# A change to a kernel

A Trainium2 kernel in raw Bass. Each change is traced through the code before it is run; then its result is given, and at the end why.

## The inputs

From the reference program:

~~~python
kernel_name = 'mk_seq_preln_d2_jaxref_r8_32ae03'
~~~

The reference program's inputs, by name, type and shape:

~~~text
L0_attn_x: float32 [8, 256, 256]
L0_attn_W: float32 [256, 256]
L0_attn_g1: float32 [16]
L0_attn_g2: float32 [16]
L0_attn_g3: float32 [16]
L0_ffn_gate_w: float32 [4, 256]
L0_ffn_w1: float32 [4, 512, 256]
L0_ffn_w3: float32 [4, 512, 256]
L0_ffn_w2: float32 [4, 256, 512]
L0_ffn_sw1: float32 [256, 256]
L0_ffn_sw3: float32 [256, 256]
L0_ffn_sw2: float32 [256, 256]
L1_attn_Wk: float32 [256, 256]
L1_attn_Wv: float32 [256, 256]
L1_attn_Wr: float32 [256, 256]
L1_attn_Wo: float32 [256, 256]
L1_attn_tm_k: float32 [1, 1, 256]
L1_attn_tm_v: float32 [1, 1, 256]
L1_attn_tm_r: float32 [1, 1, 256]
L1_attn_time_decay: float32 [256]
L1_attn_time_first: float32 [256]
L1_attn_ln_g: float32 [256]
L1_attn_ln_b: float32 [256]
L1_ffn_gate_w: float32 [8, 256]
L1_ffn_gate_b: float32 [8]
L1_ffn_w1: float32 [8, 512, 256]
L1_ffn_b1: float32 [8, 512]
L1_ffn_w2: float32 [8, 256, 256]
L1_ffn_b2: float32 [8, 256]
~~~

## The kernel

This version passes the check below. Parts that the changes do not touch are left out, as marked.

~~~python
from contextlib import ExitStack, contextmanager
import numpy as np
import concourse.bass as bass
from concourse import mybir
ALU = mybir.AluOpType
ACT = mybir.ActivationFunctionType
F32 = mybir.dt.float32
F32R = mybir.dt.float32r
AX_X = mybir.AxisListType.X
P = 128
B, T, D = 8, 256, 256
TOK = B * T
NT = TOK // P
KB = D // P
S = T // P
NH, DH = 16, 16
NP = NH // 2
LN_EPS = 1e-5
RMS_EPS = 1.1920928955078125e-07
def f32(ap):
    return ap.bitcast(F32)
def at_least(eng, semaphore, value):
    if not (isinstance(value, int) and value <= 0):
        eng.wait_ge(semaphore, value)
def upto(value, most):
    return min(value, most) if isinstance(value, int) else value
def split_product(pe, out, lhs, rhs, k_blocks):
    steps = [(a, c, k) for k in range(k_blocks) for a, c in ((0, 0), (0, 1), (1, 0))]
    for n, (a, c, k) in enumerate(steps):
        last = pe.matmul(out, lhs(a, k), rhs(c, k), start=(n == 0), stop=(n == len(steps) - 1))
    return last
def aggregate(dve, m, aggr_done):
    for t in range(NT):
        last = dve.bn_aggr(m.mv[:, t, :], m.bn6[:, t, :])
# ... lines 35 to 40 left out
    sb = lambda name, shape, dt=F32: ctx.enter_context(nc.sbuf_tensor(name, shape, dt))
    m.x_res = sb("x_res", [P, NT, D])
    m.ident = sb("ident", [P, P])
    m.bn6 = sb("bn6", [P, NT, 6])
    m.mv = sb("mv", [P, NT, 2])
    m.var_eps = sb("var_eps", [P, NT])
    m.rstd = sb("rstd", [P, NT])
# ... lines 48 to 56 left out
    m.banks = ctx.enter_context(nc.psum_tensor("banks", [P, 8, 512], F32))
# ... lines 58 to 64 left out
    x_here, id_zero, id_ready, half_ready, bn_done, aggr_done, eps_done, rstd_done = (
        nc.alloc_semaphore(n) for n in
        ("x_here", "id_zero", "id_ready", "half_ready", "bn_done", "aggr_done", "eps_done", "rstd_done"))
# ... lines 68 to 71 left out
        for half in range(2):
# ... lines 73 to 98 left out
        for name, to in (("count_up", m.count_up), ("group_starts", m.group_starts), ("token", m.token),
                         ("neg_row", m.neg_row), ("f0", m.expert_less["f0"]), ("f1", m.expert_less["f1"])):
# ... lines 101 to 115 left out
    sb = lambda name, shape, dt=F32: ctx.enter_context(nc.sbuf_tensor(f"a_{name}", shape, dt))
    sem = lambda name: nc.alloc_semaphore(f"a_{name}")
    w_stage, wt = sb("w_stage", [P, KB, D]), sb("wt", [P, KB, D])
# ... lines 119 to 125 left out
    sixteenth, mean_of = sb("sixteenth", [P, 8]), sb("mean_of", [P, 8])
    xn = sb("xn", [P, S, D])
    xt, wt_x, sq = sb("xt", [P, KB, T]), sb("wt_x", [P, KB, T]), sb("sq", [P, KB, T])
    ms_eps, rr, rr_wide = sb("ms_eps", [P, S * NH]), sb("rr", [P, S * NH]), sb("rr_wide", [P, S * NH, DH])
    ut, qt = sb("ut", [P, 2, KB, T]), sb("qt", [P, 2, 2, KB, T])
    vv, vs = sb("vv", [P, 2, S * NH, 2, DH]), sb("vs", [P, 2, S * NH, 2, DH])
# ... lines 132 to 141 left out
     eps_done, rstd_done, row_done, mean_done, w_ready) = (
# ... lines 143 to 150 left out
    scores = m.banks[:, 4:8, :].rearrange("p i (s t) -> p i s t", s=S)
    by_head = lambda tile, z: tile[:, z].rearrange("p (s k i e) r d -> p k e s i r d", s=S, k=KB, i=QH)
    def schedule(w):
        for step in (w.norm, w.turn_x, w.copy_x, w.heads, w.copy_w, w.mean_sq, w.root):
            step(0)
        for step in (w.norm, w.turn_x, w.copy_x, w.heads):
            step(1)
        for step in (w.spread, w.scale_u, w.make_q):
# ... lines 159 to 161 left out
        for step in (w.turn_u, w.take_v):
            step(0)
        for step in (w.copy_w, w.mean_sq, w.root):
# ... lines 165 to 212 left out
        last = NQ * B - 1
        for step in (w.take_out, w.rows, w.collect):
            step(last)
        for step in (w.turn_y, w.copy_y, w.project, w.add):
# ... lines 217 to 227 left out
        def norm(self, b): pass
# ... lines 229 to 234 left out
        def spread(self, b): pass
# ... lines 236 to 243 left out
        def ratio(self, n): pass
# ... lines 245 to 250 left out
        def project(self, b): pass
        def add(self, b): pass
# ... lines 253 to 286 left out
            def spread(self, b):
                pe.wait_ge(rr_ready, b + 1)
                at_least(pe, v_ready, b)
                at_least(pe, x1_done, b - 2)
                for k in range(KB):
                    for s in range(S):
                        at = s * NH + k * NH // KB
                        last = pe.matmul(own[:, k * T + s * P:k * T + (s + 1) * P],
                                         rr_wide[:, at:at + NH // KB, :].rearrange("p h d -> p (h d)"),
                                         m.ident[:], start=True, stop=True)
                last.then_inc(rr_in, 1)
# ... lines 298 to 355 left out
            def project(self, b):
                pe.wait_ge(yt_ready, b + 1)
                for s in range(S):
                    for k in range(KB):
                        last = pe.matmul(own[:, s * D:(s + 1) * D], yt[:, k, s * P:(s + 1) * P], w_g3[:, k, :],
                                         start=(k == 0), stop=(k == KB - 1))
                last.then_inc(proj_in, 1)
# ... lines 363 to 427 left out
            def norm(self, b):
                at_least(dve, xt_in, b)
                for s in range(S):
                    t = S * b + s
                    last = dve.tensor_scalar(xn[:, s, :], m.x_res[:, t, :], m.mv[:, t, 0:1],
                                             m.rstd[:, t:t + 1], ALU.subtract, ALU.mult)
                last.then_inc(xn_ready, 1)
# ... lines 435 to 490 left out
            def add(self, b):
                dve.wait_ge(proj_in, b + 1)
                two = m.x_res[:, S * b:S * b + S, :]
                dve.tensor_tensor(two, two, own.rearrange("p (s c) -> p s c", s=S), ALU.add).then_inc(x1_done, 1)
                dve.wait_ge(x1_done, b + 1)
                for t in range(S * b, S * b + S):
                    last = dve.bn_stats(m.bn6[:, t, :], m.x_res[:, t, :])
                last.then_inc(bn_done, 1)
        steps = [0]
        def then(ins):
            steps[0] += 1
            ins.then_inc(prep, 1)
            dve.wait_ge(prep, steps[0])
# ... lines 504 to 516 left out
        then(dve.scalar_tensor_tensor(out=gq_of[:, 1:2], in0=odd_f[:], scalar=1.0 / DH, in1=gq_col[:],
                                      op0=ALU.mult, op1=ALU.mult))
# ... lines 519 to 529 left out
        class Pool(Work):
            def root(self, b):
                pool.wait_ge(ms_ready, b + 1)
                pool.tensor_tensor(rr[:], ms_eps[:], m.neg_half[:, 0:S * NH], ALU.pow).then_inc(rr_found, 1)
                pool.wait_ge(rr_found, b + 1)
                at_least(pool, rr_in, b)
                pool.tensor_copy(rr_wide[:], rr[:].unsqueeze(2).broadcast_to([P, S * NH, DH])).then_inc(rr_ready, 1)
# ... lines 537 to 560 left out
    sb = lambda name, shape, dt=F32: ctx.enter_context(nc.sbuf_tensor(f"{v.tag}_{name}", shape, dt))
# ... lines 562 to 576 left out
def router_phase(nc, m, A, v, k, ctx):
    E, HS = v.experts, 256
    HSB = HS // P
    sb = lambda name, shape, dt=F32: ctx.enter_context(nc.sbuf_tensor(f"{v.tag}r_{name}", shape, dt))
    sem = lambda name: nc.alloc_semaphore(f"{v.tag}r_{name}")
    xn = sb("xn", [P, 2, S, D])
    xt_hi, xt_lo = sb("xt_hi", [P, 2, KB, S * P], F32R), sb("xt_lo", [P, 2, KB, S * P], F32R)
# ... lines 584 to 593 left out
        th, s1, h = (sb(n, [P, 2, HSB * S * P]) for n in ("th", "s1", "h"))
# ... lines 595 to 598 left out
     th_done, s1_done, h_done, hh_done, hl_done, down_done, added, hi_done, lo_done, gate_done, bias_done) = (
# ... lines 600 to 614 left out
        def slot(c, z, half):
            at = c if isinstance(c, int) else 1
            if v.shared and at > 0:
                w.second_h(c - 1, 1 - z)
            if at < C - 2:
                w.norm(c + 2, z, half + 1)
            if at < C - 1:
                w.turn(c + 1, 1 - z)
            w.products(c, z)
            if v.shared and at > 0:
                w.down(c - 1, 1 - z)
            w.weights(c, z, half)
# ... lines 627 to 640 left out
        def norm(self, c, z, half): pass
        def turn(self, c, z): pass
        def products(self, c, z): pass
# ... lines 644 to 659 left out
            def norm(self, c, z, half):
                sp.wait_ge(xn_ready, c + 1)
                sp.dma_start(k.xn_dram[0:TOK].rearrange("(c s p) d -> c p s d", s=S, p=P)[bass.ds(c, 1)].rearrange("c p s d -> p (c s) d"),
                             xn[:, z]).then_inc(stored[z], 16)
# ... lines 664 to 687 left out
            def turn(self, c, z):
                pe.wait_ge(xn_ready, c + 1)
                at_least(pe, xth, c)
                at_least(pe, xtl, c)
                for kb in range(KB):
                    for s in range(S):
                        last = pe.transpose(m.banks[:, 0, (kb * S + s) * P:(kb * S + s + 1) * P],
                                            xn[:, z, s, kb * P:(kb + 1) * P], m.ident[:])
                last.then_inc(xt_in_psum, 1)
# ... lines 697 to 731 left out
    def _(act):
        class Act(Work):
            def turn(self, c, z):
                act.wait_ge(xt_in_psum, c + 1)
                at_least(act, up_done, c - 1)
                act.activation(xt_hi[:, z].rearrange("p k t -> p (k t)"), m.banks[:, 0, :], ACT.Copy).then_inc(xth, 1)
            def products(self, c, z):
                if v.shared:
                    act.wait_ge(up_done, c + 1)
                    at_least(act, s1_done, c - 1)
                    act.activation(th[:, z], m.banks[:, 2 + 2 * z, :], ACT.Tanh, scale=v.slope / 2).then_inc(th_done, 1)
# ... lines 743 to 759 left out
    def _(dve):
        class Dve(Work):
            def norm(self, c, z, half):
                at_least(dve, xt_in_psum, c - 1)
                if not (isinstance(c, int) and c < 2):
                    dve.wait_ge(stored[z], 16 * half)
                for s in range(S):
                    at = bass.ds(S * c + s, 1)
                    last = dve.tensor_scalar(xn[:, z, s:s + 1, :], m.x_res[:, at, :], m.mv[:, at, 0],
                                             m.rstd[:, at], ALU.subtract, ALU.mult)
                last.then_inc(xn_ready, 1)
            def turn(self, c, z):
                dve.wait_ge(xth, c + 1)
                at_least(dve, up_done, c - 1)
                dve.tensor_tensor(xt_lo[:, z].rearrange("p k t -> p (k t)"), m.banks[:, 0, :],
                                  f32(xt_hi[:, z]).rearrange("p k t -> p (k t)"), ALU.subtract).then_inc(xtl, 1)
            def products(self, c, z):
# ... lines 777 to 779 left out
                if v.lin_bias:
                    ins = dve.tensor_tensor(out, lg, gate_b[:].unsqueeze(2).broadcast_to([P, E, S]), ALU.add)
                else:
                    ins = dve.tensor_copy(out, lg)
# ... lines 784 to 798 left out
            def down(self, c, z):
                dve.wait_ge(down_done, c + 1)
                two = m.x_res[:, bass.ds(S * c, S), :]
# ... lines 802 to 813 left out
        if v.lin_bias:
            flat = lambda t: t[0:2].rearrange("p e n -> p (e n)")
# ... lines 816 to 829 left out
def rank_phase(nc, m, v, k, ctx):
    E, NTL = v.experts, v.tiles
    I32, F16 = mybir.dt.int32, mybir.dt.float16
    sb = lambda name, shape, dt=F32: ctx.enter_context(nc.sbuf_tensor(f"{v.tag}k_{name}", shape, dt))
# ... lines 834 to 836 left out
    lg2, both, ex, diff, ex2 = (sb("lg2", [P, E, NT]), sb("both", [P, E, NT]), sb("ex", [P, E, NT]),
                                sb("diff", [P, NT]), sb("ex2", [P, NT]))
    total = sb("total", [P, NT])
    count, before, zeros = sb("count", [P, E, NT]), sb("before", [P, E, NT]), sb("zeros", [P, E * NT])
# ... lines 841 to 850 left out
    step, scalar_step, picks, ranked, rows_ready, listed, zeros_ready, tiles_known, first_plane = (
# ... lines 852 to 868 left out
    def _(pe):
        pe.wait_ge(ranked, 1)
        flat = both[:].rearrange("p e t -> p (e t)")
# ... lines 872 to 885 left out
    def _(dve):
        done = [0]
        def then(ins):
            done[0] += 1
            ins.then_inc(step, 1)
            dve.wait_ge(step, done[0])
# ... lines 892 to 916 left out
        flat = lambda t: t[:].rearrange("p e t -> p (e t)")
# ... lines 918 to 925 left out
        then(dve.scalar_tensor_tensor(out=base[:], in0=base[:], scalar=float(P), in1=before[:, :, 0],
                                      op0=ALU.mult, op1=ALU.subtract))
# ... lines 928 to 962 left out
def expert_phase(nc, m, v, k, ctx):
    HB, NTL, HID = v.hb, v.tiles, v.hidden
    GB, YB = 6, 4
    sb = lambda name, shape, dt=F32: ctx.enter_context(nc.sbuf_tensor(f"{v.tag}x_{name}", shape, dt))
    sem = lambda name: nc.alloc_semaphore(f"{v.tag}x_{name}")
    xg = sb("xg", [P, GB, D])
    xt_hi, xt_lo = sb("xt_hi", [P, 2, KB * P], F32R), sb("xt_lo", [P, 2, KB * P], F32R)
    th, s1, h = (sb(n, [P, 2, HID]) for n in ("th", "s1", "h"))
    ht_hi, ht_lo = sb("ht_hi", [P, 2, HID], F32R), sb("ht_lo", [P, 2, HID], F32R)
    yout = sb("yout", [P, YB, D])
    (xt_in_psum, xth, xtl, up_done, th_done, s1_done, h_done, ht_in_psum, hth, htl, down_done, y_done) = (
        sem(n) for n in
        "xt_in_psum xth xtl up_done th_done s1_done h_done ht_in_psum hth htl down_done y_done".split())
# ... lines 976 to 984 left out
    def schedule(w):
# ... lines 986 to 1025 left out
    def _(pe):
        class PE:
# ... lines 1028 to 1034 left out
            def up(self, t):
# ... lines 1036 to 1040 left out
                xt = (xt_hi, xt_lo)
# ... lines 1042 to 1095 left out
    def _(dve):
        class Dve:
# ... lines 1098 to 1110 left out
            def turn_h(self, t):
                dve.wait_ge(hth, t + 1)
                at_least(dve, down_done, t - 1)
                dve.scalar_tensor_tensor(out=ht_lo[:, t % 2, :], in0=h_turned, scalar=0.5, in1=f32(ht_hi[:, t % 2, :]),
                                         op0=ALU.mult, op1=ALU.subtract).then_inc(htl, 1)
            def down(self, t): pass
        schedule(Dve())
def gather_phase(nc, m, v, k, out, ctx):
    GB = 4
    sb = lambda name, shape, dt=F32: ctx.enter_context(nc.sbuf_tensor(f"{v.tag}c_{name}", shape, dt))
# ... lines 1121 to 1135 left out
    def _(dve):
        for t in range(NT):
            z, x_t = t % GB, m.x_res[:, t, :]
            for c in range(2):
                dve.wait_ge(gathered[z][c], 16 * (t // GB + 1))
                ins = dve.scalar_tensor_tensor(out=x_t, in0=y[:, z, c, :], scalar=k.weight[:, c, t:t + 1], in1=x_t,
                                               op0=ALU.mult, op1=ALU.add)
                if c == 0:
                    ins.then_inc(one_added, 1)
                    dve.wait_ge(one_added, t + 1)
                else:
                    ins.then_inc(both_added, 1)
    @block.sync
    def _(sp):
        for t in range(NT):
            sp.wait_ge(both_added, t + 1)
            sp.dma_start(out.rearrange("(t p) d -> p t d", p=P)[:, t, :], m.x_res[:, t, :]).then_inc(stored, 16)
        sp.wait_ge(stored, 16 * NT)
def planes_phase(nc, m, v, k, ctx):
    sb = lambda name, shape, dt=F32: ctx.enter_context(nc.sbuf_tensor(f"{v.tag}c_{name}", shape, dt))
    sem = lambda name: nc.alloc_semaphore(f"{v.tag}c_{name}")
    y = sb("y", [P, 2, NT, D])
    here = [[sem(f"here{c}{b}") for b in range(B)] for c in range(2)]
    weighed = [sem(f"weighed{c}") for c in range(2)]
    first_added, added, bn_done, aggr_done, eps_done, rstd_done = (
        sem(n) for n in "first_added added bn_done aggr_done eps_done rstd_done".split())
# ... lines 1162 to 1164 left out
    def _(act):
        for b in range(B):
            act.dma_start(y[:, 1, S * b:S * b + S, :], rows(k.y_dram[TOK:2 * TOK], b)).then_inc(here[1][b], 16)
        for b in range(B):
            for c in range(2):
                act.wait_ge(here[c][b], 16)
                for t in range(S * b, S * b + S):
                    last = act.activation(y[:, c, t, :], y[:, c, t, :], ACT.Copy, scale=k.weight[:, c, t:t + 1])
                last.then_inc(weighed[c], 1)
    @block.gpsimd
    def _(pool):
        for b in range(B):
            two = slice(S * b, S * b + S)
            pool.wait_ge(weighed[0], b + 1)
            pool.tensor_tensor(m.x_res[:, two, :], m.x_res[:, two, :], y[:, 0, two, :], ALU.add).then_inc(first_added, 1)
        pool.wait_ge(eps_done, 1)
        pool.tensor_tensor(m.rstd[:], m.var_eps[:], m.neg_half[:, 0:NT], ALU.pow).then_inc(rstd_done, 1)
    @block.vector
    def _(dve):
        for b in range(B):
            two = slice(S * b, S * b + S)
            dve.wait_ge(weighed[1], b + 1)
            dve.wait_ge(first_added, b + 1)
            dve.tensor_tensor(m.x_res[:, two, :], m.x_res[:, two, :], y[:, 1, two, :], ALU.add).then_inc(added, 1)
            dve.wait_ge(added, b + 1)
            for t in range(S * b, S * b + S):
                last = dve.bn_stats(m.bn6[:, t, :], m.x_res[:, t, :])
            last.then_inc(bn_done, 1)
        dve.wait_ge(bn_done, B)
        aggregate(dve, m, aggr_done)
        dve.tensor_scalar(m.var_eps[:], m.mv[:, :, 1], LN_EPS, None, ALU.add).then_inc(eps_done, 1)
    @block.sync
    def _(sp):
        for b in range(B):
# ... lines 1199 to 1295 stand in the diff
        for i, n in enumerate("kvro"):
            sp.dma_start(w_stage[:, i], A[f"W{n}T"].rearrange("(k p) n -> p k n", p=P)).then_inc(done["loaded"], 16)
        for i, n in enumerate("kvr"):
            sp.dma_start(tm[:, i, :], A[f"tm_{n}"].rearrange("(k p) -> p k", p=P),
                         allow_slow_non_contiguous=True).then_inc(done["loaded"], 16)
        for t, n in ((decay, "time_decay"), (first, "time_first"), (gain, "ln_g"), (shift, "ln_b")):
            sp.dma_start(t[:], A[n].rearrange("(k p) -> p k", p=P), allow_slow_non_contiguous=True).then_inc(done["loaded"], 16)
# ... lines 1303 to 1521 stand in the diff
                pool.tensor_tensor(num[:], e1a[:], e2v[:], ALU.add).then_inc(done["num_done"], 1)
# ... lines 1523 to 1533 stand in the diff
    with ExitStack() as ctx:
        m = shared_memory(nc, ctx)
        with phase(nc) as scope:
            setup_phase(nc, m, A, scope)
        with phase(nc) as scope:
            attention_phase(nc, m, A, scope)
        mixture_layer(nc, m, {name[3:]: ap for name, ap in A.items() if name.startswith("f0_")},
                      Mixture("f0", 4, 512, "all", True, 1.0, 0))
        with phase(nc) as scope:
            rwkv_phase(nc, m, A, scope)
        mixture_layer(nc, m, {name[3:]: ap for name, ap in A.items() if name.startswith("f1_")},
                      Mixture("f1", 8, 256, "two", False, 1.702, 1), out)
@contextmanager
def phase(nc):
    before = nc.snapshot_sems()
    with ExitStack() as scope:
        yield scope
    nc.clear_and_free_semaphores(nc.allocated_since(before))
    nc.all_engine_barrier()
def mixture_layer(nc, m, A, v, out=None):
# ... lines 1554 to 1566 left out
def laid_out(inputs):
# ... lines 1568 to 1570 left out
    a = {
        "L0_attn_x": i["L0_attn_x"].reshape(TOK, D),
# ... lines 1573 to 1584 left out
    for n in "kvro":
        a[f"W{n}T"] = turned(i[f"L1_attn_W{n}"])
    for n in ("tm_k", "tm_v", "tm_r", "time_decay", "time_first", "ln_g", "ln_b"):
        a[n] = i[f"L1_attn_{n}"].reshape(D)
    return {name: np.ascontiguousarray(v) for name, v in a.items()}
def kernel(**inputs):
# ... lines 1591 to 1594 left out
    A = {name[3:]: nc.dram_tensor(name, a.shape, mybir.dt.from_np(a.dtype), kind="ExternalInput").ap()
         for name, a in arrays.items()}
    out = nc.dram_tensor("out_x", (TOK, D), F32, kind="ExternalOutput").ap()
# ... lines 1598 to 1600 left out
~~~

## The check

Each version is built for the chip and then run in the instruction-level simulator with its race detector on. The run must end, and the outputs must be finite and agree with the reference within bounds. A version can fail by a data race, a semaphore race, a deadlock, NaN or inf, wrong values, a read of memory that it has not written, or a refusal by the build. The simulator fills memory that was never written with NaN and refuses most reads of bytes that still belong to an earlier tile. The race detector takes semaphore waits and drains, with what follows from them, as order. Queue order serves between TensorE's matmuls and transposes, except in the row-tile case below; on another engine it does not order a compute instruction's write after an earlier compute instruction's read, whatever the distance. It also counts as data races, when nothing orders them, two engines on one PSUM bank and 32-partition quadrant, reads included; two matmuls from different row tiles of one tiling mode into one bank and quadrant; and two Pool instructions in which different Q7 cores both read or both write the same 16 partitions, the cores being counted from each operand's start partition. A wait on an engine's compute instruction covers its earlier compute instructions. Most reads of SBUF or PSUM bytes last written under another tensor's name are refused, padding included.

## Change 1, to the kernel above

~~~diff
--- before.py
+++ after.py
@@ -1199,97 +1199,90 @@
             sp.dma_start(y[:, 0, S * b:S * b + S, :], rows(k.y_dram[0:TOK], b)).then_inc(here[0][b], 16)
 def rwkv_phase(nc, m, A, ctx):
     EB = KB
+    NEVER = -1e38
     sb = lambda name, shape, dt=F32: ctx.enter_context(nc.sbuf_tensor("r_" + name, shape, dt))
     sem = lambda name: nc.alloc_semaphore("r_" + name)
     w_stage, w_mixed = sb("w_stage", [P, 4, KB, D]), sb("w_mixed", [P, 3, 2, KB, D])
     w_hi, w_lo = sb("w_hi", [P, 3, 2, KB, D], F32R), sb("w_lo", [P, 3, 2, KB, D], F32R)
-    wo_hi, wo_lo = sb("wo_hi", [P, KB, D], F32R), sb("wo_lo", [P, KB, D], F32R)
+    wo_gain, wo_shift = sb("wo_gain", [P, EB, D]), sb("wo_shift", [P, EB, D])
     tm, tm_less = sb("tm", [P, 3, KB]), sb("tm_less", [P, 3, KB])
     decay, first, gain, shift = (sb(n, [P, EB]) for n in ("decay", "first", "gain", "shift"))
     grown = sb("grown", [P, EB])
-    mean_of = sb("mean_of", [P, P])
+    mean_of, cen_same, cen_other = sb("mean_of", [P, P]), sb("cen_same", [P, P]), sb("cen_other", [P, P])
+    neg_mean = sb("neg_mean", [P, NT])
     xn = sb("xn", [P, S, D])
     xt_hi, xt_lo = sb("xt_hi", [P, 2, KB, T + 1], F32R), sb("xt_lo", [P, 2, KB, T + 1], F32R)
-    ks, vs, th = (sb(n, [P, 2, EB, T]) for n in ("k", "v", "th"))
-    top, aa, bb = (sb(n, [P, EB, T + 1]) for n in ("top", "aa", "bb"))
-    less, ex = sb("less", [P, 4, EB, T]), sb("ex", [P, 4, EB, T])
-    dif, f2v, e2v, e1a, num, den, rden, wkv, c, sq, lnv, rw = (
-        sb(n, [P, EB, T]) for n in ("dif", "f2v", "e2v", "e1a", "num", "den", "rden", "wkv", "c", "sq", "lnv", "rw"))
+    kt, ku, vs = sb("kt", [P, 2, EB, T + 1]), sb("ku", [P, EB, T]), sb("vs", [P, EB, T])
+    th, s1 = sb("th", [P, EB, T]), sb("s1", [P, 2, EB, T])
+    less, sc, ab = sb("less", [P, 2, EB, T]), sb("sc", [P, 3, EB, T]), sb("ab", [P, 2, EB, T + 1])
+    dif, rel, ex = sb("dif", [P, EB, T]), sb("rel", [P, 2, EB, T]), sb("ex", [P, 2, EB, T])
+    e2v, e1a, num, den, rden, wkv, sq, rw = (
+        sb(n, [P, EB, T]) for n in ("e2v", "e1a", "num", "den", "rden", "wkv", "sq", "rw"))
     ve, rstd = sb("ve", [P, S]), sb("rstd", [P, S])
-    rw_hi, rw_lo = sb("rw_hi", [P, EB, T], F32R), sb("rw_lo", [P, EB, T], F32R)
-    names = ("loaded exp_decay half mixed whi wlo edges xn_ready xt_in_psum xth xtl kvr_done evac top_done dif_done "
-             "less_done exp_done f2v_done e2v_done aa_done bb_done e1a_done num_done e1b_done den_done rden_done wkv_done "
-             "mean_done c_done sq_done var_done ve_done rstd_done t_done ln_done rw_done rwh rwl out_done x_done "
-             "bn_done aggr_done eps_done next_rstd prep spread")
+    names = ("loaded prep exp_decay mixed_k mixed_v mixed_r whi wlo wo_ready edges centre_ready grown_ready neg_mean_ready "
+             "xn_ready xt_in_psum xth xtl r_done k_done v_done th_done s1_done k_ready ku_ready v_ready "
+             "top_done less_done sc_done dif_done rel_done ex_done f2v_done e2v_done scan_done e1a_done num_done "
+             "e1b_done den_done rden_done wkv_done centred sq_done rw_done shifted shift_added var_done ve_done rstd_done "
+             "out_done x_done bn_done aggr_done eps_done next_rstd")
     done = {n: sem(n) for n in names.split()}
-    NEVER = -1e38
-    def schedule(eng, w):
-        def slot(b, z, first=False, last=False):
-            if not last:
-                w.turn(b + 1, 1 - z)
-            if not first:
+    flat = lambda t: t.rearrange("p e t -> p (e t)")
+    top, k_in = kt[:, 1], kt[:, 0, :, 0:T]
+    bank = lambda n: m.banks[:, n, :]
+    def schedule(w):
+        def front(b):
+            w.turn(b)
+            w.split_x(b)
+        w.norm(0)
+        front(0)
+        w.norm(1)
+        w.products(0)
+        for b in range(B):
+            if b + 1 < B:
+                front(b + 1)
+            if b > 0:
                 w.centre(b - 1)
-            w.scores(b, z)
-            if not last:
-                w.second_x(b + 1, 1 - z)
-            if not first:
+            w.scores(b)
+            if b > 0:
+                w.square(b - 1)
+            w.grow(b)
+            w.gap(b)
+            if b > 0:
+                w.gate(b - 1)
+                w.shift(b - 1)
+            w.clamp(b)
+            if b > 0:
+                w.add_shift(b - 1)
+                w.project(b - 1)
                 w.vary(b - 1)
-            if not last:
-                w.products(b + 1, 1 - z, (0, 1))
-            w.weigh(b, z)
-            if not first:
-                w.epsilon(b - 1)
-                w.spread(b - 1)
-            if not last:
-                w.products(b + 1, 1 - z, (2,))
+            if b + 2 < B:
+                w.norm(b + 2)
+            if b + 1 < B:
+                w.products(b + 1)
+            w.scan(b)
             w.divide(b)
-            if not first:
-                w.norm(b - 1, 1 - z)
-            w.ratio(b)
-            if not isinstance(b, int) or b >= 2:
-                w.add(b - 2)
-            if not first:
-                w.second_rw(b - 1)
-            w.mean(b)
-            if not first:
-                w.out(b - 1)
-        w.turn(0, 0)
-        w.second_x(0, 0)
-        w.products(0, 0, (0, 1, 2))
-        slot(0, 0, first=True)
-        slot(1, 1)
-        with eng.Fori(0, (B - 4) // 2) as i:
-            slot(2 * i + 2, 0)
-            slot(2 * i + 3, 1)
-        slot(B - 2, 0)
-        slot(B - 1, 1, last=True)
-        w.add(B - 2)
-        w.centre(B - 1)
-        w.vary(B - 1)
-        w.epsilon(B - 1)
-        w.spread(B - 1)
-        w.norm(B - 1, 1)
-        w.second_rw(B - 1)
-        w.out(B - 1)
-        w.add(B - 1)
+            if b > 0:
+                w.add(b - 1)
+        for step in (w.centre, w.square, w.gate, w.shift, w.add_shift, w.project, w.vary, w.add):
+            step(B - 1)
     class Work:
+        def norm(self, b): pass
+        def turn(self, b): pass
+        def split_x(self, b): pass
+        def products(self, b): pass
+        def scores(self, b): pass
+        def grow(self, b): pass
+        def gap(self, b): pass
+        def clamp(self, b): pass
+        def scan(self, b): pass
+        def divide(self, b): pass
+        def centre(self, b): pass
+        def square(self, b): pass
+        def gate(self, b): pass
+        def shift(self, b): pass
+        def add_shift(self, b): pass
+        def project(self, b): pass
+        def vary(self, b): pass
         def add(self, b): pass
-        def second_x(self, b, z): pass
-        def second_rw(self, b): pass
-        def ratio(self, b): pass
-        def epsilon(self, b): pass
-        def spread(self, b): pass
-        def divide(self, b): pass
-        def scores(self, b, z): pass
-        def centre(self, b): pass
-        def turn(self, b, z): pass
-        def vary(self, b): pass
-        def weigh(self, b, z): pass
-        def norm(self, b, z): pass
-        def products(self, b, z, kinds): pass
-        def mean(self, b): pass
-        def out(self, b): pass
-    flat = lambda t: t.rearrange("p e t -> p (e t)")
     block = ctx.enter_context(nc.Block())
     @block.sync
     def _(sp):
@@ -1303,219 +1296,238 @@
     @block.tensor
     def _(pe):
         class PE(Work):
-            def turn(self, b, z):
+            def turn(self, b):
                 pe.wait_ge(done["xn_ready"], b + 1)
                 at_least(pe, done["xth"], b)
                 at_least(pe, done["xtl"], b)
                 for kb in range(KB):
                     for s in range(S):
-                        last = pe.transpose(m.banks[:, 0, (kb * S + s) * P:(kb * S + s + 1) * P],
+                        last = pe.transpose(bank(0)[:, (kb * S + s) * P:(kb * S + s + 1) * P],
                                             xn[:, s, kb * P:(kb + 1) * P], m.ident[:])
                 last.then_inc(done["xt_in_psum"], 1)
-            def products(self, b, z, kinds):
+            def products(self, b):
                 pe.wait_ge(done["xth"], b + 1)
                 pe.wait_ge(done["xtl"], b + 1)
-                at_least(pe, done["evac"], 3 * b)
                 xt, w = (xt_hi, xt_lo), (w_hi, w_lo)
-                for kind in kinds:
+                for kind, free, made in ((2, "th_done", "r_done"), (0, "ku_ready", "k_done"), (1, "v_ready", "v_done")):
+                    if b == 0:
+                        pe.wait_ge(done["wlo"], (2, 3, 1)[kind])
+                    at_least(pe, done[free], b)
                     for eb in range(EB):
                         last = split_product(
-                            pe, m.banks[:, 1 + kind, eb * T:(eb + 1) * T],
+                            pe, bank(1 + kind)[:, eb * T:(eb + 1) * T],
                             lambda a, j: w[a][:, kind, j // KB, j % KB, eb * P:(eb + 1) * P],
-                            lambda a, j: xt[a][:, z, j % KB, 1 - j // KB:T + 1 - j // KB], 2 * KB)
-                    last.then_inc(done["kvr_done"], 1)
-            def mean(self, b):
+                            lambda a, j: xt[a][:, b % 2, j % KB, 1 - j // KB:T + 1 - j // KB], 2 * KB)
+                    last.then_inc(done[made], 1)
+            def centre(self, b):
                 pe.wait_ge(done["wkv_done"], b + 1)
-                at_least(pe, done["c_done"], b)
+                at_least(pe, done["rw_done"], b)
+                at_least(pe, done["sq_done"], b)
                 for eb in range(EB):
-                    last = pe.matmul(m.banks[:, 4, 0:T], mean_of[:], wkv[:, eb, :], start=(eb == 0), stop=(eb == EB - 1))
-                last.then_inc(done["mean_done"], 1)
+                    for other in range(EB):
+                        last = pe.matmul(bank(4)[:, eb * T:(eb + 1) * T], (cen_same if other == eb else cen_other)[:],
+                                         wkv[:, other, :], start=(other == 0), stop=(other == EB - 1))
+                last.then_inc(done["centred"], 1)
+            def shift(self, b):
+                pe.wait_ge(done["s1_done"], b + 1)
+                at_least(pe, done["shift_added"], b)
+                for s in range(S):
+                    for eb in range(EB):
+                        last = pe.matmul(bank(7)[:, s * D:(s + 1) * D], s1[:, b % 2, eb, s * P:(s + 1) * P],
+                                         wo_shift[:, eb, :], start=(eb == 0), stop=(eb == EB - 1))
+                last.then_inc(done["shifted"], 1)
+            def project(self, b):
+                pe.wait_ge(done["rw_done"], b + 1)
+                at_least(pe, done["x_done"], b)
+                for s in range(S):
+                    for eb in range(EB):
+                        last = pe.matmul(bank(6)[:, s * D:(s + 1) * D], rw[:, eb, s * P:(s + 1) * P],
+                                         wo_gain[:, eb, :], start=(eb == 0), stop=(eb == EB - 1))
+                last.then_inc(done["out_done"], 1)
             def vary(self, b):
                 pe.wait_ge(done["sq_done"], b + 1)
                 at_least(pe, done["ve_done"], b)
                 for s in range(S):
                     for eb in range(EB):
-                        last = pe.matmul(m.banks[:, 5, s:s + 1], sq[:, eb, s * P:(s + 1) * P], mean_of[:, 0:1],
+                        last = pe.matmul(bank(5)[:, s:s + 1], sq[:, eb, s * P:(s + 1) * P], mean_of[:, 0:1],
                                          start=(eb == 0), stop=(eb == EB - 1))
                 last.then_inc(done["var_done"], 1)
-            def spread(self, b):
-                pe.wait_ge(done["rstd_done"], b + 1)
-                at_least(pe, done["t_done"], b)
-                for s in range(S):
-                    last = pe.matmul(m.banks[:, 7, s * P:(s + 1) * P], rstd[:, s:s + 1].broadcast_to([P, P]), m.ident[:],
-                                     start=True, stop=True)
-                last.then_inc(done["spread"], 1)
-            def out(self, b):
-                pe.wait_ge(done["rwh"], b + 1)
-                pe.wait_ge(done["rwl"], b + 1)
-                at_least(pe, done["x_done"], b)
-                r, w = (rw_hi, rw_lo), (wo_hi, wo_lo)
-                for s in range(S):
-                    last = split_product(pe, m.banks[:, 6, s * D:(s + 1) * D],
-                                         lambda a, kb: r[a][:, kb, s * P:(s + 1) * P],
-                                         lambda a, kb: w[a][:, kb, :], EB)
-                last.then_inc(done["out_done"], 1)
-        pe.wait_ge(done["wlo"], 2)
-        schedule(pe, PE())
+        pe.wait_ge(done["centre_ready"], 1)
+        pe.wait_ge(done["wo_ready"], 1)
+        pe.wait_ge(done["edges"], 1)
+        schedule(PE())
     @block.scalar
     def _(act):
         class Act(Work):
-            def turn(self, b, z):
+            def norm(self, b):
+                at_least(act, done["xt_in_psum"], b)
+                for s in range(S):
+                    t = S * b + s
+                    last = act.activation(xn[:, s, :], m.x_res[:, t, :], ACT.Identity, bias=neg_mean[:, t:t + 1],
+                                          scale=m.rstd[:, t:t + 1])
+                last.then_inc(done["xn_ready"], 1)
+            def split_x(self, b):
                 act.wait_ge(done["xt_in_psum"], b + 1)
-                at_least(act, done["kvr_done"], 3 * (b - 1))
-                act.activation(xt_hi[:, z, :, 1:T + 1], m.banks[:, 0, :].rearrange("p (k t) -> p k t", k=KB),
+                at_least(act, done["v_done"], b - 1)
+                act.activation(xt_hi[:, b % 2, :, 1:T + 1], bank(0).rearrange("p (k t) -> p k t", k=KB),
                                ACT.Copy).then_inc(done["xth"], 1)
-            def products(self, b, z, kinds):
-                at_least(act, done["wkv_done"], b - 1)
+            def products(self, b):
+                act.wait_ge(done["r_done"], b + 1)
+                at_least(act, done["s1_done"], b)
+                act.activation(flat(th[:]), bank(3), ACT.Tanh, scale=0.5).then_inc(done["th_done"], 1)
+                act.wait_ge(done["th_done"], b + 1)
                 at_least(act, done["rw_done"], b - 1)
-                for kind in kinds:
-                    to, func, scale = ((ks, ACT.Copy, 1.0), (vs, ACT.Copy, 1.0), (th, ACT.Tanh, 0.5))[kind]
-                    act.wait_ge(done["kvr_done"], 3 * b + kind + 1)
-                    act.activation(flat(to[:, z]), m.banks[:, 1 + kind, :], func, scale=scale).then_inc(done["evac"], 1)
-            def scores(self, b, z):
+                at_least(act, done["shifted"], b - 1)
+                act.activation(flat(s1[:, b % 2]), flat(th[:]), ACT.Copy, bias=1.0).then_inc(done["s1_done"], 1)
+                act.wait_ge(done["k_done"], b + 1)
+                at_least(act, done["less_done"], b)
+                act.activation(k_in, bank(1).rearrange("p (e t) -> p e t", e=EB), ACT.Copy).then_inc(done["k_ready"], 1)
+                at_least(act, done["dif_done"], b)
+                for eb in range(EB):
+                    last = act.activation(ku[:, eb, :], bank(1)[:, eb * T:(eb + 1) * T], ACT.Identity, bias=first[:, eb:eb + 1])
+                last.then_inc(done["ku_ready"], 1)
+                act.wait_ge(done["v_done"], b + 1)
+                at_least(act, done["e2v_done"], b)
+                act.activation(flat(vs[:]), bank(2), ACT.Copy).then_inc(done["v_ready"], 1)
+            def square(self, b):
+                act.wait_ge(done["centred"], b + 1)
+                at_least(act, done["var_done"], b)
+                act.activation(flat(sq[:]), bank(4), ACT.Square).then_inc(done["sq_done"], 1)
+            def grow(self, b):
                 act.wait_ge(done["less_done"], b + 1)
-                at_least(act, done["wkv_done"], b)
-                act.activation(ex[:], less[:], ACT.Exp).then_inc(done["exp_done"], 1)
-            def centre(self, b):
-                act.wait_ge(done["c_done"], b + 1)
-                at_least(act, done["var_done"], b)
-                act.activation(sq[:], c[:], ACT.Square).then_inc(done["sq_done"], 1)
-            def norm(self, b, z):
-                act.wait_ge(done["rw_done"], b + 1)
-                at_least(act, done["out_done"], b)
-                act.activation(rw_hi[:], rw[:], ACT.Copy).then_inc(done["rwh"], 1)
+                at_least(act, done["scan_done"], b)
+                act.activation(sc[:, 1:3], less[:], ACT.Exp).then_inc(done["sc_done"], 1)
+            def clamp(self, b):
+                act.wait_ge(done["dif_done"], b + 1)
+                act.activation(rel[:, 0], dif[:], ACT.Relu)
+                act.activation(rel[:, 1], dif[:], ACT.Relu, scale=-1.0).then_inc(done["rel_done"], 1)
+                act.wait_ge(done["rel_done"], b + 1)
+                at_least(act, done["num_done"], b)
+                at_least(act, done["den_done"], b)
+                act.activation(ex[:], rel[:], ACT.Exp, scale=-1.0).then_inc(done["ex_done"], 1)
         act.preload_act_table(ACT.Exp)
+        act.wait_ge(done["neg_mean_ready"], 1)
         act.wait_ge(done["loaded"], 16 * 11)
         act.activation(grown[:], decay[:], ACT.Exp).then_inc(done["exp_decay"], 1)
-        act.wait_ge(done["mixed"], 6)
-        act.activation(w_hi[:], w_mixed[:], ACT.Copy)
-        act.activation(wo_hi[:], w_stage[:, 3], ACT.Copy).then_inc(done["whi"], 1)
-        schedule(act, Act())
+        for kind, made in ((2, "mixed_r"), (0, "mixed_k"), (1, "mixed_v")):
+            act.wait_ge(done[made], KB)
+            act.activation(w_hi[:, kind], w_mixed[:, kind], ACT.Copy).then_inc(done["whi"], 1)
+        schedule(Act())
     @block.vector
     def _(dve):
         class Dve(Work):
-            def turn(self, b, z):
-                at_least(dve, done["xt_in_psum"], b)
-                for s in range(S):
-                    at = bass.ds(S * b + s, 1)
-                    last = dve.tensor_scalar(xn[:, s:s + 1, :], m.x_res[:, at, :], m.mv[:, at, 0],
-                                             m.rstd[:, at], ALU.subtract, ALU.mult)
-                last.then_inc(done["xn_ready"], 1)
-            def second_x(self, b, z):
+            def split_x(self, b):
                 dve.wait_ge(done["xth"], b + 1)
-                at_least(dve, done["kvr_done"], 3 * (b - 1))
-                dve.tensor_tensor(xt_lo[:, z, :, 1:T + 1], m.banks[:, 0, :].rearrange("p (k t) -> p k t", k=KB),
-                                  f32(xt_hi[:, z, :, 1:T + 1]), ALU.subtract).then_inc(done["xtl"], 1)
-            def scores(self, b, z):
-                dve.wait_ge(done["evac"], 3 * b + 3)
-                at_least(dve, done["less_done"], b)
+                at_least(dve, done["v_done"], b - 1)
+                dve.tensor_tensor(xt_lo[:, b % 2, :, 1:T + 1], bank(0).rearrange("p (k t) -> p k t", k=KB),
+                                  f32(xt_hi[:, b % 2, :, 1:T + 1]), ALU.subtract).then_inc(done["xtl"], 1)
+            def scores(self, b):
+                dve.wait_ge(done["k_ready"], b + 1)
                 for eb in range(EB):
-                    last = dve.tensor_tensor_scan(top[:, eb, 1:T + 1], grown[:, eb:eb + 1].broadcast_to([P, T]),
-                                                  ks[:, z, eb, :], NEVER, ALU.add, ALU.max)
+                    last = dve.tensor_tensor_scan(top[:, eb, 1:T + 1], grown[:, eb:eb + 1].broadcast_to([P, T]), k_in[:, eb, :], NEVER, ALU.add, ALU.max)
                 last.then_inc(done["top_done"], 1)
                 dve.wait_ge(done["top_done"], b + 1)
-                for eb in range(EB):
-                    last = dve.scalar_tensor_tensor(out=dif[:, eb, :], in0=ks[:, z, eb, :], scalar=first[:, eb:eb + 1],
-                                                    in1=top[:, eb, 0:T], op0=ALU.add, op1=ALU.subtract)
-                last.then_inc(done["dif_done"], 1)
-                at_least(dve, done["exp_done"], b)
-                dve.tensor_tensor(less[:, 2], top[:, :, 0:T], top[:, :, 1:T + 1], ALU.subtract)
-                dve.tensor_tensor(less[:, 3], ks[:, z], top[:, :, 1:T + 1], ALU.subtract)
-                dve.wait_ge(done["dif_done"], b + 1)
-                dve.tensor_scalar(less[:, 0], dif[:], 0.0, None, ALU.min)
-                dve.tensor_scalar(less[:, 1], dif[:], -1.0, 0.0, ALU.mult, ALU.min).then_inc(done["less_done"], 1)
-            def weigh(self, b, z):
-                def then(ins, name):
-                    ins.then_inc(done[name], 1)
-                    dve.wait_ge(done[name], b + 1)
-                dve.wait_ge(done["exp_done"], b + 1)
-                then(dve.tensor_tensor(f2v[:], ex[:, 3], vs[:, z], ALU.mult), "f2v_done")
-                for eb in range(EB):
-                    last = dve.tensor_tensor_scan(aa[:, eb, 1:T + 1], ex[:, 2, eb, :], f2v[:, eb, :], 0.0, ALU.mult, ALU.add)
-                last.then_inc(done["aa_done"], 1)
-                for eb in range(EB):
-                    last = dve.tensor_tensor_scan(bb[:, eb, 1:T + 1], ex[:, 2, eb, :], ex[:, 3, eb, :], 0.0, ALU.mult, ALU.add)
-                last.then_inc(done["bb_done"], 1)
+                at_least(dve, done["sc_done"], b)
+                dve.tensor_tensor(less[:], kt[:, :, :, 0:T], kt[:, 1:2, :, 1:T + 1].broadcast_to([P, 2, EB, T]),
+                                  ALU.subtract).then_inc(done["less_done"], 1)
+            def gap(self, b):
+                dve.wait_ge(done["ku_ready"], b + 1)
+                at_least(dve, done["rel_done"], b)
+                dve.tensor_tensor(dif[:], ku[:], top[:, :, 0:T], ALU.subtract).then_inc(done["dif_done"], 1)
+            def scan(self, b):
+                dve.wait_ge(done["f2v_done"], b + 1)
+                at_least(dve, done["e1a_done"], b)
+                for kind in range(2):
+                    for eb in range(EB):
+                        last = dve.tensor_tensor_scan(ab[:, kind, eb, 1:T + 1], sc[:, 2, eb, :], sc[:, kind, eb, :], 0.0,
+                                                      ALU.mult, ALU.add)
+                last.then_inc(done["scan_done"], 1)
             def divide(self, b):
                 def then(ins, name):
                     ins.then_inc(done[name], 1)
                     dve.wait_ge(done[name], b + 1)
-                dve.wait_ge(done["bb_done"], b + 1)
-                then(dve.tensor_tensor(den[:], ex[:, 1], bb[:, :, 0:T], ALU.mult), "e1b_done")
-                then(dve.tensor_tensor(den[:], den[:], ex[:, 0], ALU.add), "den_done")
+                dve.wait_ge(done["scan_done"], b + 1)
+                dve.wait_ge(done["ex_done"], b + 1)
+                then(dve.tensor_tensor(den[:], ex[:, 0], ab[:, 1, :, 0:T], ALU.mult), "e1b_done")
+                then(dve.tensor_tensor(den[:], den[:], ex[:, 1], ALU.add), "den_done")
                 then(dve.reciprocal(rden[:], den[:]), "rden_done")
-            def ratio(self, b):
                 dve.wait_ge(done["num_done"], b + 1)
-                at_least(dve, done["mean_done"], b)
+                at_least(dve, done["centred"], b)
                 dve.tensor_tensor(wkv[:], num[:], rden[:], ALU.mult).then_inc(done["wkv_done"], 1)
-            def centre(self, b):
-                dve.wait_ge(done["mean_done"], b + 1)
-                at_least(dve, done["sq_done"], b)
-                dve.tensor_tensor(c[:], wkv[:], m.banks[:, 4, 0:T].unsqueeze(1).broadcast_to([P, EB, T]),
-                                  ALU.subtract).then_inc(done["c_done"], 1)
-            def epsilon(self, b):
+            def gate(self, b):
+                dve.wait_ge(done["centred"], b + 1)
+                dve.wait_ge(done["s1_done"], b + 1)
+                at_least(dve, done["out_done"], b)
+                dve.tensor_tensor(flat(rw[:]), bank(4), flat(s1[:, b % 2]), ALU.mult).then_inc(done["rw_done"], 1)
+            def add_shift(self, b):
+                dve.wait_ge(done["shifted"], b + 1)
+                two = m.x_res[:, S * b:S * b + S, :]
+                dve.tensor_tensor(two, two, bank(7).rearrange("p (s c) -> p s c", s=S), ALU.add).then_inc(done["shift_added"], 1)
+            def vary(self, b):
                 dve.wait_ge(done["var_done"], b + 1)
                 at_least(dve, done["rstd_done"], b)
-                dve.tensor_scalar(ve[:], m.banks[:, 5, 0:S], LN_EPS, None, ALU.add).then_inc(done["ve_done"], 1)
-            def norm(self, b, z):
-                dve.wait_ge(done["spread"], b + 1)
-                dve.tensor_tensor(lnv[:], c[:], m.banks[:, 7, 0:T].unsqueeze(1).broadcast_to([P, EB, T]), ALU.mult).then_inc(done["t_done"], 1)
-                dve.wait_ge(done["t_done"], b + 1)
-                for eb in range(EB):
-                    last = dve.tensor_scalar(lnv[:, eb, :], lnv[:, eb, :], gain[:, eb:eb + 1], shift[:, eb:eb + 1],
-                                             ALU.mult, ALU.add)
-                last.then_inc(done["ln_done"], 1)
-                dve.wait_ge(done["ln_done"], b + 1)
-                at_least(dve, done["rwh"], b)
-                dve.scalar_tensor_tensor(out=flat(rw[:]), in0=flat(th[:, z]), scalar=1.0, in1=flat(lnv[:]),
-                                         op0=ALU.add, op1=ALU.mult).then_inc(done["rw_done"], 1)
-            def second_rw(self, b):
-                dve.wait_ge(done["rwh"], b + 1)
-                at_least(dve, done["out_done"], b)
-                dve.tensor_tensor(rw_lo[:], rw[:], f32(rw_hi[:]), ALU.subtract).then_inc(done["rwl"], 1)
+                dve.tensor_scalar(ve[:], bank(5)[:, 0:S], LN_EPS, None, ALU.add).then_inc(done["ve_done"], 1)
             def add(self, b):
                 dve.wait_ge(done["out_done"], b + 1)
-                two = m.x_res[:, bass.ds(S * b, S), :]
-                dve.tensor_tensor(two, two, m.banks[:, 6, :].rearrange("p (s c) -> p s c", s=S), ALU.add).then_inc(done["x_done"], 1)
+                dve.wait_ge(done["rstd_done"], b + 1)
+                dve.wait_ge(done["shift_added"], b + 1)
+                for s in range(S):
+                    x_t = m.x_res[:, S * b + s, :]
+                    last = dve.scalar_tensor_tensor(out=x_t, in0=bank(6)[:, s * D:(s + 1) * D], scalar=rstd[:, s:s + 1],
+                                                    in1=x_t, op0=ALU.mult, op1=ALU.add)
+                last.then_inc(done["x_done"], 1)
                 dve.wait_ge(done["x_done"], b + 1)
-                for s in range(S):
-                    at = bass.ds(S * b + s, 1)
-                    last = dve.bn_stats(m.bn6[:, at, :].rearrange("p a c -> p (a c)"),
-                                        m.x_res[:, at, :].rearrange("p a c -> p (a c)"))
+                for t in range(S * b, S * b + S):
+                    last = dve.bn_stats(m.bn6[:, t, :], m.x_res[:, t, :])
                 last.then_inc(done["bn_done"], 1)
+        dve.scalar_tensor_tensor(out=neg_mean[:], in0=m.mv[:, :, 0], scalar=-1.0, in1=m.rstd[:], op0=ALU.mult,
+                                 op1=ALU.mult).then_inc(done["neg_mean_ready"], 1)
         dve.wait_ge(done["loaded"], 16 * 11)
         dve.tensor_scalar(tm_less[:], tm[:], -1.0, 1.0, ALU.mult, ALU.add).then_inc(done["prep"], 1)
         dve.tensor_scalar(gain[:], gain[:], 0.5, None, ALU.mult)
         dve.tensor_scalar(shift[:], shift[:], 0.5, None, ALU.mult).then_inc(done["prep"], 1)
-        dve.wait_ge(done["exp_decay"], 1)
         dve.wait_ge(done["prep"], 2)
-        dve.tensor_scalar(grown[:], grown[:], -1.0, None, ALU.mult).then_inc(done["prep"], 1)
-        for kind in range(3):
+        for n, (kind, made) in enumerate(((2, "mixed_r"), (0, "mixed_k"), (1, "mixed_v"))):
             for kb in range(KB):
                 dve.tensor_scalar(w_mixed[:, kind, 0, kb, :], w_stage[:, kind, kb, :], tm[:, kind, kb:kb + 1], None, ALU.mult)
                 dve.tensor_scalar(w_mixed[:, kind, 1, kb, :], w_stage[:, kind, kb, :], tm_less[:, kind, kb:kb + 1], None,
-                                  ALU.mult).then_inc(done["mixed"], 1)
-        dve.wait_ge(done["whi"], 1)
-        dve.tensor_tensor(w_lo[:], w_mixed[:], f32(w_hi[:]), ALU.subtract).then_inc(done["wlo"], 1)
-        dve.tensor_tensor(wo_lo[:], w_stage[:, 3], f32(wo_hi[:]), ALU.subtract).then_inc(done["wlo"], 1)
+                                  ALU.mult).then_inc(done[made], 1)
+            if n > 0:
+                before = (2, 0)[n - 1]
+                dve.wait_ge(done["whi"], n)
+                dve.tensor_tensor(w_lo[:, before], w_mixed[:, before], f32(w_hi[:, before]), ALU.subtract).then_inc(done["wlo"], 1)
+        dve.wait_ge(done["whi"], 3)
+        dve.tensor_tensor(w_lo[:, 1], w_mixed[:, 1], f32(w_hi[:, 1]), ALU.subtract).then_inc(done["wlo"], 1)
+        for eb in range(EB):
+            dve.tensor_scalar(wo_gain[:, eb, :], w_stage[:, 3, eb, :], gain[:, eb:eb + 1], None, ALU.mult)
+            last = dve.tensor_scalar(wo_shift[:, eb, :], w_stage[:, 3, eb, :], shift[:, eb:eb + 1], None, ALU.mult)
+        last.then_inc(done["wo_ready"], 1)
         dve.wait_ge(done["edges"], 1)
-        schedule(dve, Dve())
+        dve.wait_ge(done["exp_decay"], 1)
+        dve.tensor_scalar(grown[:], grown[:], -1.0, None, ALU.mult).then_inc(done["grown_ready"], 1)
+        dve.wait_ge(done["grown_ready"], 1)
+        schedule(Dve())
         dve.wait_ge(done["bn_done"], B)
         aggregate(dve, m, done["aggr_done"])
         dve.tensor_scalar(m.var_eps[:], m.mv[:, :, 1], LN_EPS, None, ALU.add).then_inc(done["eps_done"], 1)
     @block.gpsimd
     def _(pool):
         class Pool(Work):
+            def grow(self, b):
+                pool.wait_ge(done["sc_done"], b + 1)
+                pool.wait_ge(done["v_ready"], b + 1)
+                at_least(pool, done["scan_done"], b)
+                pool.tensor_tensor(sc[:, 0], sc[:, 1], vs[:], ALU.mult).then_inc(done["f2v_done"], 1)
+            def clamp(self, b):
+                pool.wait_ge(done["ex_done"], b + 1)
+                pool.tensor_tensor(e2v[:], ex[:, 1], vs[:], ALU.mult).then_inc(done["e2v_done"], 1)
             def vary(self, b):
                 pool.wait_ge(done["ve_done"], b + 1)
-                at_least(pool, done["spread"], b)
+                at_least(pool, done["x_done"], b)
                 pool.tensor_tensor(rstd[:], ve[:], m.neg_half[:, 0:S], ALU.pow).then_inc(done["rstd_done"], 1)
-            def weigh(self, b, z):
-                pool.wait_ge(done["exp_done"], b + 1)
-                pool.wait_ge(done["evac"], 3 * b + 3)
-                pool.tensor_tensor(e2v[:], ex[:, 0], vs[:, z], ALU.mult).then_inc(done["e2v_done"], 1)
-                pool.wait_ge(done["aa_done"], b + 1)
-                pool.tensor_tensor(e1a[:], ex[:, 1], aa[:, :, 0:T], ALU.mult).then_inc(done["e1a_done"], 1)
+            def scan(self, b):
+                pool.wait_ge(done["scan_done"], b + 1)
+                pool.tensor_tensor(e1a[:], ex[:, 0], ab[:, 0, :, 0:T], ALU.mult).then_inc(done["e1a_done"], 1)
                 pool.wait_ge(done["e1a_done"], b + 1)
                 pool.wait_ge(done["e2v_done"], b + 1)
                 at_least(pool, done["wkv_done"], b)
@@ -1523,11 +1535,12 @@
         for part in (xt_hi, xt_lo):
             pool.memset(f32(part[:, :, :, 0]), 0.0)
         pool.memset(top[:, :, 0], NEVER)
-        pool.memset(aa[:, :, 0], 0.0)
-        pool.memset(mean_of[:], 1.0 / D)
-        pool.memset(bb[:, :, 0], 0.0).then_inc(done["edges"], 1)
+        pool.memset(ab[:, :, :, 0], 0.0)
+        pool.memset(cen_other[:], -1.0 / D)
+        pool.memset(mean_of[:], 1.0 / D).then_inc(done["edges"], 1)
         pool.wait_ge(done["edges"], 1)
-        schedule(pool, Pool())
+        pool.tensor_tensor(cen_same[:], m.ident[:], mean_of[:], ALU.subtract).then_inc(done["centre_ready"], 1)
+        schedule(Pool())
         pool.wait_ge(done["eps_done"], 1)
         pool.tensor_tensor(m.rstd[:], m.var_eps[:], m.neg_half[:, 0:NT], ALU.pow).then_inc(done["next_rstd"], 1)
 def build_program(nc, A, out):
~~~

### Trace

1. The hunks, in order.
- Allocations: `wo_hi/wo_lo` become `wo_gain/wo_shift`. `cen_same`, `cen_other`, `neg_mean`, `kt`, `ku`, `s1`, `sc`, `ab` and `rel` are new. `less` and `ex` shrink, and `lnv`, `c`, `rw_hi/lo` go. The semaphore names are redrawn.
- Schedule: unrolled over b = 0..7, software pipelined.
- PE: banks 0 (transpose), 1-3 (k, v, r), 4 (`centre`, now two halves of T), 5 (variance), 6 (`project`), 7 (`shift`).
- Act: makes `xn`, `xt_hi`, `th`, `s1`, `k_in`, `ku`, `vs`, `sq` from bank 4, `sc`, `rel`, `ex`; preparation by kind.
- Vector: `xt_lo`, `top`, `less`, `dif`, `ab`, `den`, `wkv`, `rw` from bank 4, the two adds into `x_res`; weight preparation.
- Pool: `sc[:,0]`, `e2v`, `rstd`, `e1a`, `cen_same`, edge memsets.

2. Space and loading. The per-tile buffers go from about 62 KiB to about 54 KiB per partition, and `cen_*` add 1 KiB, so there is no pressure. `loaded` receives 4 + 3 + 4 = 11 DMAs, which matches 16*11. `kt` puts k at index 0 and `top` at 1. Column T of index 0 is never written; is it read? `less` reads `kt[:, :, :, 0:T]` and, for columns 1..T, only `kt[:, 1:2]`. `top[:, :, 0]` is memset before `edges`, for which Vector waits. No unwritten byte is read.

3. Arithmetic. less0 = k - top_next, less1 = top_prev - top_next; sc1 and sc2 are their exponentials and sc0 = sc1*v. The scans use `sc[:, 2]` as decay and `sc[:, kind]` as addend, giving a and b. With dif = k + u - top, exp(-relu(dif)) weights the state and exp(-relu(-dif)) weights v, as `den` and `e2v` use them. At t = 0, dif is about 1e38, which is finite, and its exponential goes to 0. Centring: (I - 1/D) on the same block, -1/D on the other. Scaling by rstd after the projection is legal, since rstd is per token and tokens lie on the partitions of bank 6. The tile `shift` and the method `shift` do not collide: method bodies and the preparation resolve to the tile.

4. Operands. `less` has three free dims. `add` takes bank 6 as its one PSUM tensor input and x_res as the other. `gate` takes bank 4 and s1. Pool touches no PSUM. All outputs of Act, Vector and Pool are F32 or F32R in SBUF. Nothing here looks refused.

5. Progress. First trip: norm(0), turn(0), split, norm(1) waits `xt_in_psum` 1, products(0). Iteration b = 0: turn(1), scores(0), grow, gap, clamp, norm(2) waits `xt_in_psum` 2 (turn(1) gave it), products(1), scan, divide. In products(1) Act waits `less_done` 1, `dif_done` 1, `e2v_done` 1, all from earlier steps of iteration 0. Middle trip b = 4: PE centre(3) waits `wkv_done` 4, from divide(3). project(3) waits `rw_done` 4 and `x_done` 3, from add(2) in iteration 3. Pool vary(3) waits `ve_done` 4 and `x_done` 3. Tail b = 7: the same waits in order. No cycle appears.

6. Same-engine write after read on Act and Vector. Is `rel` overwritten while the last `ex` reads it? clamp(b) waits `dif_done` b+1; Vector's gap(b) follows divide(b-1), which waited `ex_done` b. Closed. `top` rewritten in scores(b) after gap(b-1) read it: divide(b-1) waited `ex_done` b, which follows Act's wait on `dif_done` b. Closed. `th` has `at_least(act, done["s1_done"], b)`. `s1` at b%2 has `rw_done` b-1 and `shifted` b-1. `rden` is rewritten after gate(b-1) waited `centred`, itself behind `wkv_done` b. Pool's `e2v` is rewritten behind `ex_done` b+1, for which Act waited `num_done` b. Closed.

7. PSUM banks with two engines.
- Bank 0: Act reads, then Vector after `xth`; PE's turn waits both. Ordered.
- Banks 1, 2, 3: Act alone reads, and PE waits `ku_ready`, `v_ready`, `th_done`.
- Banks 5, 6, 7: Vector alone reads, and PE waits `ve_done`, `x_done`, `shift_added`.
- Bank 4: two readers. Act: `act.activation(flat(sq[:]), bank(4), ACT.Square)` after `act.wait_ge(done["centred"], b + 1)`. Vector: `dve.tensor_tensor(flat(rw[:]), bank(4), flat(s1[:, b % 2]), ALU.mult)` after `centred` b+1, `s1_done` b+1, `out_done` b.
Both cover all 128 partitions, hence the same quadrants. Is one ordered after the other?

8. From square to gate, for block 0, in iteration b = 1. Act's order is products(1), then square(0), grow(1), clamp(1). Before gate(0) Vector has waited `k_ready` 2 and `ku_ready` 2 (both from products(1), before square(0)), `sc_done` 1 (grow(0)), `rel_done` 1 (clamp(0)), `centred` 1 and `s1_done` 1. None comes from square(0) or a later Act instruction. The first later Act signal is `sc_done` 2, and Vector reaches it only through `f2v_done` 2 in scan(1), after gate(0). `centred` 1 comes from PE, whose centre(0) waits only `wkv_done` 1 beyond earlier trips.

9. From gate to square. square(0) waits `centred` 1 and `var_done` 0. Act's earlier waits reach Vector only as far as `dif_done` 1, `xtl`-side work and the like; no `rw_done` 1 is awaited before it. Act does wait `rw_done` b-1 in products(b), but products(2), where that value is 1, comes after square(0). So neither direction holds. Middle trip, square(3)/gate(3) in iteration 4: Act's last `rw_done` wait is 3, in products(4), and gate(3) makes 4. Tail, square(7)/gate(7): `rw_done` 4..7 at most, gate(7) makes 8. Unordered on every trip. PE's centre waits both `rw_done` and `sq_done`, which protects the next write only, not the two reads from each other.

10. The Trainium skill's page "PSUM — Partial Sum Buffer" states that a ScalarE read and a VectorE read of one bank and quadrant at once collide, with an error and wrong reader data; the check counts reads as well. Vector has gap(1) before gate(0), but that delay is no order.

11. Remaining places. `x_res`: add_shift(b) follows `shifted`, which rests on `s1_done` b+1, later than Act's norm(b). `add` waits `shift_added`. Weights: each `w_hi` waits its `mixed_*` at KB = 2, and `w_lo` waits `whi` 1, 2, 3. PE's `wlo` thresholds 1, 2, 3 match the order r, k, v. `centre_ready` guards `cen_same`. These close.

12. The forecast is a data race on bank 4 between Act's square and Vector's gate, first for block 0. Both are released by the same `centred` increment and nothing orders them on any schedule. No build refusal, deadlock or unwritten read was found ahead of it.

Verdict before the run: it fails with a data race (chance of passing: 5 in 100).

### Result

The version failed with a data race.

~~~text
PsumBankConflict: PSUM bank conflict (core 0): DVE READ(banks) and the earlier Activation READ(banks) both use PSUM bank 4, partitions 0-31, and nothing orders them: the earlier instruction is Activation instruction #439 and engine DVE is only synchronized with Activation instructions through #438.
Prior Instruction I-12137 : ACT Activation wait:S[r_centred]>=1 out=[dt.float32@r_sq_set:[[512, 128], [1, 512]]] in=[dt.float32@banks_set+2048:[[4096, 128], [1, 512]], 0, 1, 0] func=ActivationFunctionType.Square  update:S[r_sq_done]++1
Current Instruction I-12429 : DVE TensorTensor wait:S[r_s1_done]>=1 out=[dt.float32@r_rw_set:[[512, 128], [1, 512]]] in=[dt.float32@banks_set+2048:[[4096, 128], [1, 512]], dt.float32@r_s1_set:[[1024, 128], [1, 512]]] op=AluOpType.mult  update:S[r_rw_done]++1
~~~

## Trying a fix

Steps 7 to 9 found this fault: ACT #439, the `Square` read of bank 4, races with Vector's `rw` multiply, since Vector is synchronized with Activation only through #438. The gate needs a wait on `sq_done`, because square already precedes it in the schedule.

~~~diff
--- before.py
+++ after.py
@@ -1457,4 +1457,5 @@
             def gate(self, b):
                 dve.wait_ge(done["centred"], b + 1)
+                dve.wait_ge(done["sq_done"], b + 1)
                 dve.wait_ge(done["s1_done"], b + 1)
                 at_least(dve, done["out_done"], b)
~~~

The count b + 1 of `sq_done` is square(b), so gate(b) reads bank 4 only after it. Square(b) needs `centred` b + 1 and `var_done` b, neither of which depends on gate(b), so no cycle arises. No other printed bank has two unordered readers. The remaining risk is a second fault or a wrong value that the first report hid, which the recount of the buffers makes unlikely. Chance of passing: 90 in 100.

The patched version passed the check.

The pass confirms that the fault is cured on every trip and that no second fault or wrong value lay behind it; the patched version was not run on a chip. The wait adds only the missing order and keeps both reads of bank 4, giving up only their overlap. The kept `centred` wait is already implied. Making `square` wait for `rw_done` b + 1 would also serve, with `grow` then behind the gate.

## Why change 1 failed

The check and the PSUM skill page forbid two engines on one bank and quadrant without order, reads included. Before the change only Vector read bank 4 in `rwkv_phase`, making `c`, and Act squared `c` from SBUF after `c_done`. That page reports ScalarE and VectorE reads colliding on trn2, with an error and mostly wrong reader data. A chip is exposed to harm whenever the two overlap.

The trace in hindsight. The forecast was right, and by the real cause. Steps 7 to 9 decided it: two readers of bank 4, tested for order in both directions.

Step 8 is incomplete in "Act's order is products(1), then square(0)". Iteration 1 opens with `front(2)`, so `split_x(2)` stands between them, and Vector's `split_x` has also waited for `xth` 3. That signal precedes the square, so the conclusion holds, and it explains how far the message says Vector was synchronized.

The failing run settles the missing order for the first block only, since it stopped there; the later trips in step 9 rest on the code. The patched version ran to the end, which bears out the claims of no deadlock, no build refusal and no unwritten read.

To carry over. When a change makes two engines use one PSUM bank and quadrant, reads included, check that waits, direct or through other engines, order one use after the other; a wait by PE on two readers before its next write does not order them.
